# A change to a kernel

A Trainium2 kernel in raw Bass. Each change is traced through the code before it is run; then its result is given, and at the end why.

## The inputs

From the reference program:

~~~python
kernel_name = 'mk_gnn_preln_d2_gnn_r16_4a58ac'
~~~

The reference program's inputs, by name, type and shape:

~~~text
x: float32 [5000, 64]
src: int32 [165000]
dst: int32 [165000]
edge_attr_64: float32 [165000, 64]
edge_weight: float32 [165000]
L0_gnn_encW: float32 [64, 64]
L0_gnn_encb: float32 [64]
L0_gnn_eencW: float32 [64, 64]
L0_gnn_eencb: float32 [64]
L0_gnn_convW1: float32 [4, 64, 128]
L0_gnn_convb1: float32 [4, 128]
L0_gnn_convLnG: float32 [4, 128]
L0_gnn_convLnB: float32 [4, 128]
L0_gnn_convW2: float32 [4, 128, 64]
L0_gnn_convb2: float32 [4, 64]
L0_gnn_t: float32 [4]
L0_gnn_normG: float32 [4, 64]
L0_gnn_normB: float32 [4, 64]
L0_gnn_linW: float32 [64, 64]
L0_gnn_linb: float32 [64]
~~~

## The kernel

This version passes the check below. Parts that the changes do not touch are left out, as marked.

~~~python
from contextlib import ExitStack
import concourse.bass as bass
from concourse import mybir
F32 = mybir.dt.float32
BF16 = mybir.dt.bfloat16
I32 = mybir.dt.int32
ALU = mybir.AluOpType
ACT = mybir.ActivationFunctionType
AX_X = mybir.AxisListType.X
P = 128
N, D, E, L = 5000, 64, 165000, 4
D2 = 2 * D
NT = N // 125
NPAD = P * NT
K = 12
W = P * K
NW = 54
HALF = NW * W
LAST = 4
LW = NW - LAST // 2 + LAST
FULLW = LW - LAST
EPAD = 2 * HALF
GT = 4
NG = K // GT
# ... lines 25 to 35 left out
NC_CHUNK = 5
CT = NT // NC_CHUNK
MC = 10
MT = NT // MC
# ... lines 40 to 43 left out
ROWS = EPAD // W
ROWS_REAL = E // W
assert B_PARTS * K == B_REAL and NPAD == 5120 and CPART * CTILE == FLAT and ZCOLS * P * NW * L == EPAD * D
class Chain:
    def __init__(self, eng, sem, base=0):
        self.eng, self.sem, self.base, self.n = eng, sem, base, 0
    def __call__(self, ins):
        self.n += 1
        ins.then_inc(self.sem, 1)
        self.eng.wait_ge(self.sem, self.base + self.n)
def gnn(nc, x, src, dst, edge_attr, edge_weight, encW, encb, eencW, eencb, W1, b1, lnG, lnB, W2, b2,
# ... lines 55 to 58 left out
    src_tile, wgt_tile, lo_tile, hi_tile = (dram(f"{n}_tile", [EPAD]) for n in ("src", "wgt", "lo", "hi"))
# ... lines 60 to 62 left out
    h_tab = dram("h_tab", [NPAD, D])
# ... lines 64 to 67 left out
    with ExitStack() as whole:
        def sb(name, shape, dt=F32, ctx=whole):
            return ctx.enter_context(nc.sbuf_tensor(name, shape, dt))[tuple([slice(None)] * len(shape))]
        def sem(name):
            return whole.enter_context(nc.semaphore(name))
# ... lines 73 to 76 left out
        last_idx = sb("last_idx", [P, NT], I32)
        first_idx = sb("first_idx", [P, NT], I32)
        win_hot = sb("win_hot", [P, LW])
        patch_i = sb("patch_i", [P, 3], I32)
        cpen = sb("cpen", [1, 1])
        x_acc = sb("x_acc", [P, NT, D])
        xin = sb("xin", [P, NT, D])
        h_cur = sb("h_cur", [P, NT, D])
        W1s = sb("W1s", [D + 1, L, D2])
        W2s = sb("W2s", [D2, L, D])
        lnGs = sb("lnGs", [D2, L])
        lnBs = sb("lnBs", [D2, L])
        ln_eps = sb("ln_eps", [P, 1])
        b2s = sb("b2s", [P, L, D])
        nGs = sb("nGs", [P, L, D])
        nBs = sb("nBs", [P, L, D])
        ts = sb("ts", [P, L])
# ... lines 94 to 99 stand in the diff
        turn = whole.enter_context(nc.psum_tensor("turn", [P, 1024], F32))[:, :]
        ps = [bank[:, i * 512:(i + 1) * 512] for bank, count in ((zl, 3), (rx, 3), (turn, 2)) for i in range(count)]
        with ExitStack() as c:
            dflat_i = sb("dflat_i", [P, FLAT], I32, c)
# ... lines 104 to 108 left out
            row_i = sb("node_row_i", [P, P + 1], I32, c)
            row_t_i = sb("node_col_i", [P, NT], I32, c)
# ... lines 111 to 125 left out
            before = sb("before", [P, NT], F32, c)
# ... lines 127 to 143 left out
            cleared, pool_made, id_made = sem("cleared"), sem("pool_made"), sem("id_made")
            in_dst, in_par, in_x, in_enc, in_bfirst, in_cpen = (
                sem(f"in_{n}") for n in ("dst", "par", "x", "enc", "bfirst", "cpen"))
            out_tabs, out_dst, out_pen, out_h = (
                sem(f"out_{n}") for n in ("tabs", "dst", "pen", "h"))
            dst_f, pen_f, bcnt_ok, bcnt_ps, tiles_ok, cnt_ok = (
                sem(f"has_{n}") for n in ("dstf", "penf", "bcnt", "bcntps", "tiles", "cnt"))
            hots_ok, tiles_ps, end1_ok, prev_ps, before_ps = (
                sem(f"has_{n}") for n in ("hots", "tilesps", "end1", "prevps", "beforeps"))
            xnT_ps, xnT_sb, enc_ps, enc_sb = (
                sem(f"has_{n}") for n in ("xnTps", "xnTsb", "encps", "encsb"))
            g_cleared, norm_v, norm_a, norm_g = (sem(n) for n in ("g_cleared", "norm_v", "norm_a", "norm_g"))
            RG = 5
            in_rows = [sem(f"in_rows{i}") for i in range(RG)]
            set_step = sem("set_step")
            N_CLEAR = 7
            with nc.Block() as block:
# ... lines 161 to 171 stand in the diff
                    sp.wait_ge(pen_f, 1)
                    sp.dma_start(run_pen[0:EPAD].rearrange("(p i) -> p i", i=FLAT), pen[:, :]).then_inc(out_pen, 16)
                    sp.dma_start(run_pen[EPAD:EPAD + 16].unsqueeze(0), pen_end[:, :]).then_inc(out_pen, 16)
                    sp.wait_ge(out_pen, 32)
                    sp.dma_start(cpen_b[:, :], run_pen[HALF:HALF + 1].unsqueeze(0)).then_inc(in_cpen, 16)
                    for k in range(NC_CHUNK):
                        sp.wait_ge(enc_sb, k + 1)
                        sp.dma_start(h_tab.rearrange("(p t) d -> p t d", t=NT)[:, k * CT:(k + 1) * CT, :],
                                     h_cur[:, k * CT:(k + 1) * CT, :]).then_inc(out_h, 16)
                    sp.wait_ge(cleared, N_CLEAR)
                    sp.wait_ge(g_cleared, 1)
                    sp.dma_start(sums[ZROW:ZROW + P, 0:D], ones[:, 0:D]).then_inc(out_tabs, 16)
# ... lines 184 to 189 stand in the diff
                    g.dma_start(b_first_i[:, :], dst[HALF:HALF + 1].partition_broadcast(P)).then_inc(in_bfirst, 16)
                    g.iota(row_i[:, :], [[NT, P + 1]], 0, 0).then_inc(pool_made, 1)
                    g.iota(row_t_i[:, :], [[1, NT]], -NT, 0).then_inc(pool_made, 1)
                    g.iota(node_i[:, :], [[1, NT]], 0, NT).then_inc(pool_made, 1)
                    g.iota(win_i[:, 0:FULLW], [[W, FULLW]], HALF, 0).then_inc(pool_made, 1)
                    g.iota(win_i[:, FULLW:LW + 1], [[W // 2, LAST + 1]], HALF + FULLW * W, 0).then_inc(pool_made, 1)
# ... lines 196 to 208 left out
                                    ALU.mult).then_inc(norm_g, 1)
                    g.wait_ge(tiles_ok, 1)
                    g.wait_ge(out_dst, 32)
# ... lines 212 to 217 stand in the diff
                    for p0, p1 in ((0, 112), (112, N // NT)):
                        a.dma_start(h_cur[p0:p1, :, :].rearrange("p t d -> p (t d)"),
# ... lines 220 to 224 left out
                    a.dma_start(attrW[D:D2, D:D2], eencW).then_inc(in_par, 16)
                    with nc.allow_non_contiguous_dma("columns of parameters, once"):
                        a.dma_start(attrB[0:D, :], eencb.unsqueeze(1)).then_inc(in_par, 16)
                        a.dma_start(attrB[D:D2, :], eencb.unsqueeze(1)).then_inc(in_par, 16)
# ... lines 229 to 235 left out
                    for dest, v in ((nGs, normG), (nBs, normB)):
                        a.dma_start(dest[:, 0:L - 1, :].rearrange("p l d -> p (l d)"),
                                    v[1:L, :].rearrange("l d -> (l d)").partition_broadcast(P)).then_inc(in_par, 16)
                        a.dma_start(dest[:, L - 1, :], v[0, :].partition_broadcast(P)).then_inc(in_par, 16)
# ... lines 240 to 254 left out
                def _(pe):
# ... lines 256 to 295 left out
                def _(v):
# ... lines 297 to 360 left out
                    v.wait_ge(enc_sb, NC_CHUNK)
# ... lines 362 to 370 left out
                    link(v.tensor_tensor(win_hot[:, :], win_le[:, 0:LW], win_le[:, 1:LW + 1], ALU.subtract))
# ... lines 372 to 387 left out
                    link(v.tensor_copy(first_idx[:, :], before[:, :]))
                    link(v.scalar_tensor_tensor(out=cnt_t[:, :], in0=cnt_r[:, :], scalar=-1.0 - ZROW, in1=has[:, :],
# ... lines 390 to 404 stand in the diff
            u = [sb(f"u{i}", [P, W], F32, c) for i in range(2)]
            segmax = sb("segmax", [P, W], F32, c)
# ... lines 407 to 409 left out
            st_all = sb("st_all", [P, 2, 2, K, D2], F32, c)
# ... lines 411 to 413 left out
            wmax = sb("wmax", [P, LW], F32, c)
            wjunk = sb("wjunk", [P, LW], F32, c)
            wmean = sb("wmean", [P, 3, L], F32, c)
            tcur = sb("tcur", [P, 2], F32, c)
            ncur = sb("ncur", [P, 2, D], F32, c)
            lncur = sb("lncur", [D2, 2], F32, c)
            W1c = sb("W1c", [D + 1, D2], F32, c)
            W2c = sb("W2c", [D2, D], F32, c)
            prow = sb("prow", [1, 4, D2], F32, c)
# ... lines 423 to 426 left out
            ptmp = sb("ptmp", [1, 2, D], F32, c)
            pagg = sb("pagg", [1, 2, D], F32, c)
# ... lines 429 to 453 stand in the diff
                sem(n) for n in ("z_ps", "u_ok", "l_ok", "diff_ok", "ex_ok", "max_ok", "sums_ok", "back_ps", "back_sb"))
            dve_step, node_step, centre_step, den_ok, tcur_ok, gather_go = (
                sem(n) for n in ("dve_step", "node_step", "centre_step", "den_ok", "tcur_ok", "gather_go"))
            carry_ok, prow_ps, pold_in, pdiff_ok, pexp_ok, pnew_ok, patched = (
                sem(n) for n in ("carry_ok", "prow_ps", "pold_in", "pdiff_ok", "pexp_ok", "pnew_ok", "patched"))
            hin_ok, hinT_ps, hinT_sb, y_ps, ysum_ok, yroot_ok, y_ok, yT_ps, zT_sb, o_ps = (
                sem(n) for n in ("hin_ok", "hinT_ps", "hinT_sb", "y_ps", "ysum_ok", "yroot_ok", "y_ok", "yT_ps", "zT_sb",
                                 "o_ps"))
            x_ok, xsum_ok, xroot_ok, ha_ok, h_ok, tab_out = (
                sem(n) for n in ("x_ok", "xsum_ok", "xroot_ok", "ha_ok", "h_ok", "tab_out"))
            at_ps, at_sb, heads_zero, load_go = sem("at_ps"), sem("at_sb"), sem("heads_zero"), sem("load_go")
            BU = 2 * NG
            idx_last_in, feat_out = sem("idx_last_in"), [sem(f"feat_out{i}") for i in range(2)]
            FT0 = 16
            LAST_LISTS = sum(E - h * HALF - FULLW * W - s * W // 2 > 0 for s in range(LAST) for h in range(2))
            Z0, U0, L0, M0, S0, BP0, BS0, A0, D0 = DEPTH * NG, NG, 2, 2, 2, 2 * BU, BU + 1, 2, 1
            PAIRS = LW // 2
            FULL_PAIRS = FULLW // 2
            XG_LAYER = 32 * GT * FULLW // DEPTH + 32 * GT // 2 * LAST // DEPTH
# ... lines 473 to 483 left out
            with nc.Block() as block:
                @block.sync
                def _(sp):
# ... lines 487 to 494 left out
                    def load_penalties(g, w, b):
                        sp.wait_ge(max_ok, g + 1)
                        sp.wait_ge(l_ok, g + 1)
                        sp.sem_inc(load_go, 1)
# ... lines 499 to 510 left out
                    def load_small(g, s, b, first):
                        sp.wait_ge(z_ps, NG * g + NG - NG * 2 + Z0)
                        at_ = FULLW * W + s * W // 2
                        if first:
                            for h in range(2):
                                kept = min(max(E - h * HALF - at_, 0), W // 2)
                                n, begin = (kept // (K // 2), h * HALF + at_) if kept else (P, 0)
                                piece = slice(begin, begin + n * K // 2)
                                sp.dma_start(ea[b][0:n, h, 0:K // 2, :], edge_attr[piece, :].rearrange("(p k) f -> p k f", k=K // 2)
                                             ).then_inc(ea_in[b], 16)
                        else:
                            sp.dma_start(turned[b][:, :, 0:GC // 2], feat_v[FULLW + s, :, :, 0:GC // 2]).then_inc(ea_in[b], 16)
                        sp.wait_ge(max_ok, g + 1)
                        sp.wait_ge(l_ok, g + 1)
                        sp.sem_inc(load_go, 1)
                        for h in range(2):
# ... lines 527 to 537 stand in the diff
                            for h in range(2):
                                n = min(max(E - h * HALF - at_, 0), W // 2) // (K // 2)
                                if n:
                                    sp.dma_start(idx_last[0:n, s, h, :], src[h * HALF + at_:h * HALF + at_ + n * K // 2]
                                                 .rearrange("(p k) -> p k", k=K // 2)).then_inc(idx_last_in, 16)
                    halves = sums[0:EPAD, :].rearrange("(h x) c -> h x c", h=2)
                    def store_small(g, s, b):
                        sp.wait_ge(back_sb, BU * (g + 1) + BS0)
                        begin = FULLW * W + s * W // 2
                        sp.dma_start(halves[:, begin:begin + W // 2, :].rearrange("h (p k) c -> p h (k c)", k=K // 2),
                                     st[b][:, :, 0:K // 2, :].rearrange("p h k c -> p h (k c)")).then_inc(st_out[b], 16)
# ... lines 549 to 552 left out
                    head_pieces = run_head[0:EPAD, :].rearrange("(g p i) d -> g p (i d)", g=L * NW, p=P)
                    def clear(g):
                        sp.dma_start(head_pieces[g], zeros[:, :]).then_inc(heads_zero, 16)
                    def store_nodes(k):
# ... lines 557 to 578 stand in the diff
                                load(l * LW + 2 * i + 2 + b, 2 * i + 2 + b, b, first)
                                if first:
                                    keep_features(2 * i + b, b)
                                store(l * LW + 2 * i + b, 2 * i + b, b)
                                clear(l * NW + 2 * i + b)
                        for b in range(2):
                            load_small(l * LW + FULLW + b, b, b, first)
                            if first:
                                keep_features(FULLW - 2 + b, b)
                            store(l * LW + FULLW - 2 + b, FULLW - 2 + b, b)
                            clear(l * NW + FULLW - 2 + b)
                        for b in range(2):
                            load_small(l * LW + FULLW + 2 + b, 2 + b, b, first)
                            if first:
                                keep_features(FULLW + b, b, GT // 2)
                            store_small(l * LW + FULLW + b, b, b)
                            clear(l * NW + FULLW + b)
                        for b in range(2):
                            if first:
                                keep_features(FULLW + 2 + b, b, GT // 2)
                            store_small(l * LW + FULLW + 2 + b, 2 + b, b)
                        for b in range(2):
                            sp.wait_ge(st_out[b], 16 * PAIRS * (l + 1) + 32)
                        sp.dma_start(pold.rearrange("p a d -> p (a d)"), sums[bass.ds(last, 1), :]).then_inc(pold_in, 16)
                        sp.dma_start(hrow[:, :], h_tab[bass.ds(split, 1), :]).then_inc(pold_in, 16)
                        sp.wait_ge(pnew_ok, l + 1)
                        sp.dma_start(h_tab[bass.ds(split, 1), :], hnew[:, :]).then_inc(patched, 16)
                        sp.wait_ge(patched, 32 * l + 16)
                        sp.dma_start(h_cur[:, bass.ds(split_t, 1), :], h_tab.rearrange("(p t) d -> p t d", t=NT)
                                     [:, bass.ds(split_t, 1), :]).then_inc(patched, 16)
                        for b in range(2):
                            sp.wait_ge(feat_out[b], 16 * PAIRS + FT0)
                            load((l + 1) * LW + b, b, b, False)
                        for k in range(MC):
                            sp.wait_ge(h_ok, MC * l + k + 1)
                            store_nodes(k)
                    layer(0, True)
                    with sp.Fori(1, L) as l:
                        layer(l, False)
                    sp.wait_ge(tab_out, 16 * MC * L + 16)
                    sp.wait_ge(out_lists, 16 * 5)
                    sp.wait_ge(out_tabs, 16 * (2 + ACCS))
                    sp.wait_ge(heads_zero, 16 * L * NW)
                    for b in range(2):
                        sp.wait_ge(ea_in[b], 32 * PAIRS + 16 * (PAIRS * (L - 1) + 1))
                        sp.wait_ge(rp_in[b], rp_count(L, 0, GT))
                @block.gpsimd
                def _(g_):
                    def window(g, w, l, b, gt=GT, small=None):
                        if small is None:
                            g_.wait_ge(idx_ok, l * FULLW + w + 1)
                            g_.sem_inc(gather_go, 1)
                        for k in range(NG * gt):
                            if k % gt == 0:
                                g_.wait_ge(z_ps, NG * g + k // gt + 1 - NG * DEPTH + Z0)
                                g_.sem_inc(gather_go, 1)
                            for h in range(2):
# ... lines 636 to 648 stand in the diff
                            g_.wait_ge(st_out[b], 16 * PAIRS * (l + 1) + 32)
                            g_.sem_inc(gather_go, 1)
# ... lines 651 to 656 stand in the diff
                    pe.sem_inc(back_ps, BP0)
                    def forward(g, i, l, b, turn_, place, gt=GT):
                        pe.wait_ge(ea_in[b], ea_count(l, i))
                        first = isinstance(l, int)
                        for gr in range(NG if first else 0):
                            pe.wait_ge(at_sb, NG * g + gr + 1 - 2 + A0)
                            if gr == 0:
                                pe.wait_ge(back_sb, BU * (g - 1) + BS0)
                            for j in range(gt):
                                for h in range(2):
                                    ins = pe.matmul(ps[6 + (b + gr) % 2][h * D:(h + 1) * D, j * P:(j + 1) * P],
                                                    ea[b][:, h, gr * gt + j, :], ident[:, :], start=True, stop=True)
                            ins.then_inc(at_ps, 1)
                        pe.wait_ge(diff_ok, g + D0)
                        for gr in range(NG):
                            if first:
                                pe.wait_ge(at_sb, NG * g + gr + 1 + A0)
                            pe.matmul(ps[gr][:, 0:gt * P], attrW[:, :], (at if first else turned)[b][:, gr, 0:gt * P],
                                      start=True, stop=True)
                            pe.wait_ge(xg_in[place][gr], xg_count(l, turn_, gt, NG * place + gr))
# ... lines 677 to 681 left out
                    def back(g, b, gt=GT):
                        for r in range(BU):
                            gr, s_ = r % NG, r // NG
# ... lines 685 to 694 left out
                    def layer(l):
# ... lines 696 to 709 left out
                        pe.wait_ge(back_sb, BU * (g0 + LW) + BS0)
# ... lines 711 to 714 left out
                        pe.wait_ge(u_ok, NG * (g0 + LW) + U0)
                        pe.wait_ge(patched, 32 * (l + 1))
                        base = MC * l
                        for k in range(MC + 1):
# ... lines 719 to 730 left out
                            if k < MC:
# ... lines 732 to 736 left out
                            if k:
# ... lines 738 to 740 left out
                                for j in range(MT):
                                    ins = pe.matmul(ps[2][:, j * D:(j + 1) * D], zT[:, j * P:(j + 1) * P], W2c[:, :],
                                                    start=True, stop=True)
                                ins.then_inc(o_ps, 1)
                    layer(0)
                    with pe.Fori(1, L) as l:
# ... lines 747 to 753 stand in the diff
                            a.dma_start(dest[r0:r1, :], lst[r0 * W:r1 * W].rearrange("(r i) -> r i", i=W)).then_inc(in_lists, 16)
                        a.dma_start(dest[ROWS_REAL:ROWS, 0:E - whole_rows], lst[whole_rows:E].unsqueeze(0)).then_inc(in_lists, 16)
                    a.sem_inc(u_ok, U0)
                    for b in range(2):
                        a.sem_inc(feat_out[b], FT0)
                    a.sem_inc(at_sb, A0)
                    a.sem_inc(l_ok, L0)
                    a.sem_inc(back_sb, BS0)
                    for b in range(2):
                        a.sem_inc(st_out[b], 32)
                    def logits(g, i, l, b, gt=GT):
                        width = NG * gt * P
                        for gr in range(NG if isinstance(l, int) else 0):
                            a.wait_ge(z_ps, NG * (g - 1) + gr + 1 + Z0)
                            a.wait_ge(at_ps, NG * g + gr + 1)
                            if gr == 0:
                                a.wait_ge(feat_out[b], 16 * i + FT0)
                            a.activation(at[b][:, gr, 0:gt * P], ps[6 + (b + gr) % 2][:, 0:gt * P], ACT.Copy).then_inc(at_sb, 1)
# ... lines 772 to 774 left out
                        for gr in range(NG):
                            a.wait_ge(z_ps, NG * g + gr + 1 + Z0)
# ... lines 777 to 782 left out
                    def empty(g, i, l, b, gt=GT):
                        a.wait_ge(st_out[b], 16 * (l * PAIRS + i) + 32)
                        for r in range(BU):
                            gr, s_ = r % NG, r // NG
# ... lines 787 to 795 left out
                    def layer(l):
# ... lines 797 to 854 left out
                def _(v):
                    lists = idx_full.rearrange("p w h k -> p (w h k)")
                    v.wait_ge(idx_full_in, 32)
                    for b in range(DEPTH):
                        v.tensor_copy(idx[b].rearrange("p h k -> p (h k)"), lists[:, b * 2 * K:(b + 1) * 2 * K]).then_inc(idx_ok, 1)
                    v.sem_inc(max_ok, M0)
                    v.sem_inc(ha_ok, 1)
                    v.sem_inc(sums_ok, S0)
                    v.sem_inc(diff_ok, D0)
                    STEPS = 6
                    def next_lists(w, b):
                        v.tensor_copy(idx[b].rearrange("p h k -> p (h k)"), lists[:, bass.ds(w * 2 * K, 2 * K)]).then_inc(idx_ok, 1)
                    def window(g, w, i, l, b, place, width=W):
                        link = Chain(v, dve_step, g * STEPS)
                        v.wait_ge(l_ok, g + 1 + L0)
                        if width == W:
                            next_lists(w + DEPTH, place)
                        link(v.tensor_tensor_scan(rx[:, 0:width], rp[b][:, 0:width], zl[:, 0:width], carry[:, 0:1], ALU.min, ALU.max))
                        v.tensor_tensor_scan(segmax[:, 0:width][:, ::-1], rp[b][:, 1:width + 1][:, ::-1], rx[:, 0:width][:, ::-1], -BIG,
                                             ALU.min, ALU.max).then_inc(max_ok, 1)
                        v.wait_ge(max_ok, g + 1 + M0)
                        v.tensor_scalar(step[:, :], segmax[:, 0:1], carry[:, 0:1], 0.0, ALU.subtract, ALU.max)
                        v.tensor_copy(wmax[:, w:w + 1] if isinstance(w, int) else wmax[:, bass.ds(w, 1)], segmax[:, 0:1])
                        v.tensor_tensor(rx[:, 0:width], segmax[:, 0:width], zl[:, 0:width], ALU.subtract).then_inc(diff_ok, 1)
                        v.wait_ge(diff_ok, g + 1 + D0)
                        link(v.tensor_copy(carry[:, 0:1], segmax[:, width - 1:width]))
                        v.wait_ge(ex_ok, g + 1)
                        link(v.tensor_scalar(start2[:, :], carry[:, 1:3], step[:, :], None, ALU.mult))
                        v.wait_ge(back_ps, BU * (g - 1) + BP0)
                        v.tensor_tensor_scan(den[b][:, 0:width], keep[b][:, 0:width], rx[:, 0:width], start2[:, 0:1],
                                             ALU.mult, ALU.add).then_inc(den_ok, 1)
                        link(v.scalar_tensor_tensor(out=rx[:, 0:width], in0=u[b][:, 0:width], scalar=EPS, in1=rx[:, 0:width],
                                                    op0=ALU.add, op1=ALU.mult))
                        v.tensor_tensor_scan(num[b][:, 0:width], keep[b][:, 0:width], rx[:, 0:width], start2[:, 1:2],
                                             ALU.mult, ALU.add).then_inc(sums_ok, 1)
                        v.wait_ge(sums_ok, g + 1 + S0)
                        link(v.tensor_copy(carry[:, 1:2], den[b][:, width - 1:width]))
# ... lines 892 to 897 stand in the diff
                    for n, (mat, parts, width) in enumerate(((W1s, D + 1, D2), (W2s, D2, D), (b2s, P, D))):
                        mean = wmean[0:parts, n, :]
                        link(v.tensor_reduce(mean, mat[:, :, :], AX_X, ALU.add))
                        link(v.tensor_scalar(mean, mean, 1.0 / width, None, ALU.mult))
                        link(v.tensor_tensor(mat[:, :, :], mat[:, :, :], mean.unsqueeze(2).broadcast_to([parts, L, width]),
                                             ALU.subtract))
                    v.memset(hinT[D:D + 1, :], 1.0)
                    def by_edge(t):
                        return t.rearrange("r (p j) -> r p j", j=K)
                    def by_tile(t):
                        return t.rearrange("r (j p) -> r p j", j=K)
# ... lines 909 to 911 left out
                    link(v.tensor_copy(by_edge(src_t), by_tile(src_i)))
                    v.tensor_copy(by_edge(off_t), by_tile(wgt_n))
                    link(v.tensor_scalar(lo_t[:, :], src_t[:, :], 1.0 / NT, 0.5 / NT - 0.5, ALU.mult, ALU.add))
# ... lines 915 to 917 left out
                    link(v.scalar_tensor_tensor(out=hi_t[:, :], in0=lo_t[:, :], scalar=-float(NT), in1=src_t[:, :],
# ... lines 919 to 926 left out
                        else:
                            ins.then_inc(lists_ok, 1)
# ... lines 929 to 936 stand in the diff
                    v.wait_ge(lin_ok, 1)
                    v.wait_ge(idx_full_in, 16 * 6)
                    with v.Fori(0, L) as l:
# ... lines 940 to 942 left out
                        v.tensor_copy(W1c[:, :], W1s[:, bass.ds(l, 1), :].rearrange("k l m -> k (l m)"))
                        v.tensor_copy(W2c[:, :], W2s[:, bass.ds(l, 1), :].rearrange("k l m -> k (l m)"))
                        v.wait_ge(ha_ok, MC * l + 1)
                        v.tensor_copy(ncur[:, 0:1, :], nGs[:, bass.ds(l, 1), :])
                        v.tensor_copy(ncur[:, 1:2, :], nBs[:, bass.ds(l, 1), :])
                        v.tensor_copy(lncur[:, 0:1], lnGs[:, bass.ds(l, 1)])
                        v.tensor_copy(lncur[:, 1:2], lnBs[:, bass.ds(l, 1)])
                        v.tensor_tensor(x_acc[:, :, :], x_acc[:, :, :], b2s[:, bass.ds(l, 1), :].broadcast_to([P, NT, D]),
                                        ALU.add)
                        link(v.tensor_copy(tcur[:, 0:1], ts[:, bass.ds(l, 1)]))
                        v.tensor_scalar(tcur[:, 1:2], tcur[:, 0:1], EPS, None, ALU.mult).then_inc(tcur_ok, 1)
                        with v.Fori(0, FULLW // DEPTH) as i:
                            for n in range(DEPTH):
                                window(l * LW + DEPTH * i + n, DEPTH * i + n, DEPTH // 2 * i + n // 2, l, n % 2, n)
                        for s in range(LAST):
                            window(l * LW + FULLW + s, FULLW + s, FULL_PAIRS + s // 2, l, s % 2, None, W // 2)
                        v.wait_ge(dve_step, (l + 1) * LW * STEPS)
# ... lines 960 to 964 left out
                        link(v.tensor_tensor(pmax[:, :], prow[:, 0, 0:D], prow[:, 3, D:D2], ALU.max))
                        v.tensor_tensor(pdiff[:, 0, :], pmax[:, :], prow[:, 0, 0:D], ALU.subtract)
                        v.tensor_tensor(pdiff[:, 1, :], pmax[:, :], prow[:, 3, D:D2], ALU.subtract).then_inc(pdiff_ok, 1)
# ... lines 968 to 973 left out
                        link(v.reciprocal(pagg[:, :, :], pair[:, :, 0, :]))
                        link(v.tensor_tensor(pagg[:, :, :], pair[:, :, 1, :], pagg[:, :, :], ALU.mult))
# ... lines 976 to 981 stand in the diff
                                v.wait_ge(dn_in[k], dn_count(l))
                                if k > 1:
                                    v.wait_ge(hinT_ps, base + k - 1)
                                agg = hin[:, k % 2, :, :]
                                link(v.reciprocal(agg, dn[:, cs, 0:D]))
                                v.tensor_tensor(agg, dn[:, cs, D:D2], agg, ALU.mult).then_inc(hin_ok, 1)
                            if 1 < k < MC + 2:
# ... lines 989 to 992 left out
                            if 0 < k <= MC:
# ... lines 994 to 997 left out
                                v.tensor_tensor(y[:, :, :], ps[6 + (k - 1) % 2].rearrange("p (t d) -> p t d", d=D2),
                                                yinv.unsqueeze(2).broadcast_to([P, MT, D2]), ALU.mult).then_inc(y_ok, 1)
# ... lines 1000 to 1012 left out
        with ExitStack() as c:
# ... lines 1014 to 1047 left out
            fclr, ftri, ftrash, fT_ps, fT_sb, fo_ps, fo_ok, f_step, fh_ok, h2_out = (
                sem(f"f_{n}") for n in ("clr", "tri", "trash", "Tps", "Tsb", "ops", "ook", "step", "hok", "h2out"))
            fc_ok, fsum_ok, froot_ok = (sem(f"f_{n}") for n in ("centred", "sum", "root"))
            hd_in, ls_in, run_in = ([sem(f"{n}{i}") for i in range(2)] for n in ("hd_in", "ls_in", "run_in"))
            added = [sem(f"added{i}") for i in range(ACCS)]
            heads_out, hdT_ps, kept_ok, scan_ok, gh_ps, gh_sb = (
                sem(n) for n in ("heads_out", "hdT_ps", "kept_ok", "scan_ok", "gh_ps", "gh_sb"))
            eq_ok, merged_ps, v_sb, tgt_ok, m_step, scat_go, landed = (
                sem(n) for n in ("eq_ok", "merged_ps", "v_sb", "tgt_ok", "m_step", "scat_go", "landed"))
            z_ok, zsum_ps = sem("z_ok"), sem("zsum_ps")
            tab_in, tab_sum, out_ok = [sem("tab_in0"), sem("tab_in1")], sem("tab_sum"), sem("out_ok")
# ... lines 1059 to 1068 left out
            with nc.Block() as block:
                @block.sync
                def _(sp):
# ... lines 1072 to 1077 left out
                    def load_lists(w, b):
                        sp.wait_ge(scan_ok, NG * w - NG + SC0)
                        for h in range(2):
                            sp.dma_start(rp[b][h * D:(h + 1) * D, :], run_pen[bass.ds(h * HALF + w * W, W)]
                                         .partition_broadcast(D)).then_inc(run_in[b], 16)
                        sp.wait_ge(tgt_ok, w + 1)
                        sp.sem_inc(load_go, 1)
                        for h in range(2):
                            piece = bass.ds(h * HALF + w * W, W)
                            for dest, lst in ((sf, src_tile), (wl, wgt_tile), (lol, lo_tile), (hil, hi_tile)):
                                sp.dma_start(dest[b][:, h, :], lst[piece].rearrange("(p k) -> p k", k=K)).then_inc(ls_in[b], 16)
                            sp.dma_start(srcB[b][:, h, :], src_flat[bass.ds(h * HALF + w * W, W)]
                                         .partition_broadcast(P)).then_inc(ls_in[b], 16)
                    for b in range(2):
                        load_lists(b, b)
                    sp.wait_ge(fh_ok, MC)
# ... lines 1094 to 1113 left out
                    sp.dma_start(out.rearrange("(p t) d -> p (t d)", t=NT),
                                 xin[0:N // NT, :, :].rearrange("p t d -> p (t d)")).then_inc(out_ok, 16)
                    sp.wait_ge(out_ok, 16)
                @block.gpsimd
                def _(g_):
                    g_.sem_inc(landed, 1)
                    g_.iota(trash_i[:, :], [[1, 1]], TRASH, 1).then_inc(ftrash, 1)
                    g_.iota(row_i[:, :], [[1, P]], 0, 0).then_inc(ftrash, 1)
                    g_.wait_ge(fclr, 1)
                    g_.affine_select(out=tri[:, :], in_=tri[:, :], compare_op=ALU.is_gt, fill=0.0, base=0,
                                     pattern=[[-1, P]], channel_multiplier=1).then_inc(ftri, 1)
                    for t_ in range(NT):
                        if t_ % MT == 0:
                            g_.wait_ge(fh_ok, t_ // MT + 1)
                        g_.indirect_dma_start(run_head[:, :], bass.IndirectOffsetOnAxis(
                            ap=first_idx[:, t_:t_ + 1], axis=0), h_cur[:, t_, :], None).then_inc(heads_out, 16)
                    def scatter(w, b, first=False):
                        g_.wait_ge(tgt_ok, w + 1 + T0)
                        g_.sem_inc(scat_go, 1)
                        for t_ in range(ST):
                            if t_ % TB == 0:
                                g_.wait_ge(v_sb, NB * w + t_ // TB + 1 + V0)
                                g_.sem_inc(scat_go, 1)
                            i, r = t_ % ACCS, t_ // ACCS
                            if not first or r:
                                g_.wait_ge(added[i], 16 * (WRITES[i] * w + r))
                                g_.sem_inc(landed if t_ == ACCS - 1 else scat_go, 1)
                            elif t_ == ACCS - 1:
                                g_.sem_inc(landed, 1)
# ... lines 1143 to 1151 left out
                def _(pe):
                    pe.sem_inc(merged_ps, MP0)
                    pe.sem_inc(hdT_ps, HP0)
                    pe.sem_inc(gh_ps, GP0)
                    pe.sem_inc(zsum_ps, ZS0)
# ... lines 1157 to 1170 left out
                    pe.wait_ge(fo_ok, MC)
# ... lines 1172 to 1211 left out
                    def window(w, b, nxt, second):
                        for n in range(XT - 1):
                            if n < NB:
                                merge(w, b, n)
                            if n < NG - 1 and nxt is not None:
                                heads_of(w + 1, nxt, 1 - b, n + 1)
                            add_up(w, b, n)
                        if nxt is not None:
                            for g in range(NG):
                                rows_of(w + 1, 1 - b, g)
                        if second is not None:
                            heads_of(w + 2, second, b, 0)
                        add_up(w, b, XT - 1)
# ... lines 1225 to 1235 left out
                def _(a):
                    a.sem_inc(v_sb, V0)
                    a.sem_inc(gh_sb, GS0)
# ... lines 1239 to 1285 left out
                def _(v):
                    v.sem_inc(tgt_ok, T0)
                    v.sem_inc(scan_ok, SC0)
                    v.sem_inc(z_ok, Z0)
# ... lines 1290 to 1370 left out
                    def window(w, i, b, nxt):
                        link = Chain(v, m_step, (w + 1) * MS)
                        for n in range(XT):
                            spread_out(w, b, n)
                            if nxt is None:
                                continue
                            if n < NG:
                                spread(w + 1, 1 - b, n)
                            compare(w + 1, nxt, 1 - b, n, link)
                            if n == NG:
                                hots(w + 1, nxt, 1 - b, link)
                        if nxt is not None:
                            targets(w + 1, 1 - b, link)
                            assert link.n == MS, link.n
# ... lines 1385 to 1403 left out
                    for i in range(ACCS):
                        v.wait_ge(tab_in[i % 2], 16 * (i // 2 + 1))
                        v.tensor_tensor(xin[:, :, :], xin[:, :, :], tabs[i % 2][:, :, :], ALU.add).then_inc(tab_sum, 1)
# ... lines 1407 to 1429 left out
~~~

## The check

Each version is built for the chip and then run in the instruction-level simulator with its race detector on. The run must end, and the outputs must be finite and agree with the reference within bounds. A version can fail by a data race, a semaphore race, a deadlock, NaN or inf, wrong values, a read of memory that it has not written, or a refusal by the build. The simulator fills memory that was never written with NaN and refuses most reads of bytes that still belong to an earlier tile.

## Change 1, to the kernel above

~~~diff
--- before.py
+++ after.py
@@ -94,6 +94,11 @@
         linWs = sb("linWs", [D, D])
         linbs = sb("linbs", [P, D])
         stats = sb("stats", [P, 3, NT])
+        DEPTH = 4
+        idx_full = sb("idx_full", [P, FULLW + DEPTH, 2, K], I32)
+        xg = [sb("xg0", [P, K, 2, D])]
+        xg_in = [[sem(f"xg_in{i}_{gr}") for gr in range(NG)] for i in range(DEPTH)]
+        idx_full_in = sem("idx_full_in")
         zeros = sb("zeros", [P, ZCOLS])
         zl = whole.enter_context(nc.psum_tensor("zl", [P, W], F32))[:, :]
         rx = whole.enter_context(nc.psum_tensor("rx", [P, W], F32))[:, :]
@@ -161,11 +166,17 @@
                 @block.sync
                 def _(sp):
                     real = (P - 1) * FLAT
+                    def load_lists(place, w0, w1):
+                        for h in range(2):
+                            begin = h * HALF + w0 * W
+                            sp.dma_start(idx_full[:, place:place + w1 - w0, h, :], src[begin:begin + (w1 - w0) * W]
+                                         .rearrange("(w p k) -> p w k", p=P, k=K)).then_inc(idx_full_in, 16)
                     sp.wait_ge(cleared, 1)
                     for p0, p1 in ((0, 112), (112, P - 1)):
                         sp.dma_start(dflat_i[p0:p1, :], dst[p0 * FLAT:p1 * FLAT].rearrange("(p i) -> p i", i=FLAT)
                                      ).then_inc(in_dst, 16)
                     sp.dma_start(dflat_i[P - 1:P, 0:FLAT_REAL], dst[real:E].unsqueeze(0)).then_inc(in_dst, 16)
+                    load_lists(0, 0, DEPTH)
                     sp.wait_ge(dst_f, 1)
                     sp.dma_start(dst_tab[0:TILES, :].rearrange("(p j) e -> p (j e)", p=P), dflat[:, :]).then_inc(out_dst, 16)
                     sp.dma_start(dst_tab[TILES:TILES + 1, :], padrow[:, :]).then_inc(out_dst, 16)
@@ -184,6 +195,8 @@
                     sp.dma_start(sums[ZROW:ZROW + P, D:D2], zero[:, 0:D]).then_inc(out_tabs, 16)
                     for a in acc:
                         sp.dma_start(a.rearrange("(p t) d -> p (t d)", p=P), zero[:, :]).then_inc(out_tabs, 16)
+                    load_lists(DEPTH, DEPTH, FULLW)
+                    load_lists(FULLW, 0, DEPTH)
                     sp.wait_ge(out_h, 16 * NC_CHUNK)
                 @block.gpsimd
                 def _(g):
@@ -212,6 +225,12 @@
                     for t in range(NT):
                         g.indirect_dma_start(rows[:, t, :], None, dst_tab[:, :], bass.IndirectOffsetOnAxis(
                             ap=cnt_i[:, t:t + 1], axis=0)).then_inc(in_rows[t * RG // NT], 16)
+                    g.wait_ge(out_h, 16 * NC_CHUNK)
+                    g.wait_ge(idx_full_in, 32)
+                    for t in range(K):
+                        for h in range(2):
+                            g.indirect_dma_start(xg[0][:, t, h, :], None, h_tab[:, :], bass.IndirectOffsetOnAxis(
+                                ap=idx_full[:, 0, h, t:t + 1], axis=0)).then_inc(xg_in[0][t // GT], 16)
                 @block.scalar
                 def _(a):
                     a.wait_ge(cleared, 2)
@@ -390,15 +409,13 @@
                                                 op0=ALU.add, op1=ALU.mult))
                     link(v.tensor_scalar(cnt_t[:, :], cnt_t[:, :], float(ZROW), None, ALU.add))
                     link(v.tensor_copy(last_idx[:, :], cnt_t[:, :]))
-        DEPTH = 4
         with ExitStack() as c:
-            xg = [sb(f"xg{i}", [P, K, 2, D], F32, c) for i in range(DEPTH)]
+            xg += [sb(f"xg{i}", [P, K, 2, D], F32, c) for i in range(1, DEPTH)]
             ea = [sb(f"ea{i}", [P, 2, K, D], F32, c) for i in range(2)]
             at = [sb(f"at{i}", [P, NG, GC], F32, c) for i in range(2)]
             turned = [e.rearrange("p h k d -> p (h k d)").rearrange("p (g c) -> p g c", c=GC) for e in ea]
             idx = [sb(f"idx{i}", [P, 2, K], I32, c) for i in range(DEPTH)]
-            idx_full = sb("idx_full", [P, FULLW + DEPTH, 2, K], I32, c)
-            idx_ok, idx_full_in = sem("idx_ok"), sem("idx_full_in")
+            idx_ok = sem("idx_ok")
             idx_last = sb("idx_last", [P, LAST, 2, K // 2], I32, c)
             rp = [sb(f"rp{i}", [P, W + 1], BF16, c) for i in range(2)]
             keep = [sb(f"keep{i}", [P, W], BF16, c) for i in range(2)]
@@ -429,25 +446,25 @@
             hrow = sb("hrow", [1, D], F32, c)
             hnew = sb("hnew", [1, D], F32, c)
             dn = st_all.rearrange("p b h k c -> p (b h k) c")[:, 0:NT, :]
-            hin = sb("hin", [P, 2, MT, D], F32, c)
+            node_room = sb("node_room", [P, 3 * MT * P], F32, c)
+            hin = node_room[:, 0:MT * P].rearrange("p (n t d) -> p n t d", n=2, d=D)
             hinT = sb("hinT", [D + 1, MT * P], F32, c)
-            y = sb("y", [P, MT, D2], F32, c)
+            y = node_room[:, MT * P:2 * MT * P].rearrange("p (t d) -> p t d", d=D2)
             sqjunk = sb("sqjunk", [P, MT, D2], BF16, c)
             yroot = sb("yroot", [P, 2, MT], F32, c)
             xroot = sb("xroot", [P, 2, MT], F32, c)
             yinv = sb("yinv", [P, MT], F32, c)
             xinv = sb("xinv", [P, MT], F32, c)
-            zT = sb("zT", [D2, MT * P], F32, c)
+            zT = node_room[:, 2 * MT * P:3 * MT * P]
             src_i = segmax[0:ROWS, :].bitcast(I32)
             src_n = den[0][0:ROWS, :]
             wgt_n = den[1][0:ROWS, :]
-            src_t = xin.rearrange("p t d -> p (t d)")[0:ROWS, 0:W]
+            src_t = node_room[0:ROWS, 0:W]
             lo_t = num[0][0:ROWS, :]
             hi_t = num[1][0:ROWS, :]
             off_t = x_acc.rearrange("p t d -> p (t d)")[0:ROWS, 0:W]
             pads_ok, in_lists, list_step, lists_ok, out_lists, fx_in, lin_ok = (
                 sem(n) for n in ("pads_ok", "in_lists", "list_step", "lists_ok", "out_lists", "fx_in", "lin_ok"))
-            xg_in = [[sem(f"xg_in{i}_{gr}") for gr in range(NG)] for i in range(DEPTH)]
             ea_in, rp_in, st_out = (
                 [sem(f"{n}{i}") for i in range(2)] for n in ("ea_in", "rp_in", "st_out"))
             z_ps, u_ok, l_ok, diff_ok, ex_ok, max_ok, sums_ok, back_ps, back_sb = (
@@ -527,11 +544,6 @@
                             begin = h * HALF + at_
                             sp.dma_start(rp[b][h * D:(h + 1) * D, 0:W // 2 + 1], run_pen[begin:begin + W // 2 + 1]
                                          .partition_broadcast(D)).then_inc(rp_in[b], 16)
-                    def load_lists(place, w0, w1):
-                        for h in range(2):
-                            begin = h * HALF + w0 * W
-                            sp.dma_start(idx_full[:, place:place + w1 - w0, h, :], src[begin:begin + (w1 - w0) * W]
-                                         .rearrange("(w p k) -> p w k", p=P, k=K)).then_inc(idx_full_in, 16)
                     def load_small_lists():
                         for s in range(LAST):
                             at_ = FULLW * W + s * W // 2
@@ -557,22 +569,17 @@
                         sp.dma_start(h_tab.rearrange("(p t) d -> p t d", t=NT)[:, k * MT:(k + 1) * MT, :],
                                      h_cur[:, k * MT:(k + 1) * MT, :]).then_inc(tab_out, 16)
                     sp.sem_inc(tab_out, 16)
-                    load_lists(0, 0, DEPTH)
                     load(0, 0, 0, True)
                     load(1, 1, 1, True)
-                    sp.wait_ge(pads_ok, 3)
-                    load_lists(DEPTH, DEPTH, FULLW)
-                    load_lists(FULLW, 0, DEPTH)
+                    sp.wait_ge(pads_ok, 4)
                     load_small_lists()
+                    sp.dma_start(xin[0:N // NT, :, :].rearrange("p t d -> p (t d)"),
+                                 x.rearrange("(p t) d -> p (t d)", t=NT)).then_inc(fx_in, 16)
                     tiled = "(r i) -> r i"
                     sp.wait_ge(lists_ok, 1)
                     for n, (dest, lst) in enumerate(((src_flat, src_n), (src_tile, src_t), (wgt_tile, wgt_n), (lo_tile, lo_t),
                                                      (hi_tile, hi_t))):
                         sp.dma_start(dest.rearrange(tiled, i=W), lst[:, :]).then_inc(out_lists, 16)
-                    sp.wait_ge(out_lists, 16 * 5)
-                    sp.wait_ge(pads_ok, 4)
-                    sp.dma_start(xin[0:N // NT, :, :].rearrange("p t d -> p (t d)"),
-                                 x.rearrange("(p t) d -> p (t d)", t=NT)).then_inc(fx_in, 16)
                     def layer(l, first):
                         with sp.Fori(0, FULL_PAIRS - 1) as i:
                             for b in range(2):
@@ -636,13 +643,16 @@
                                 g_.indirect_dma_start(xg[b][:, k, h, :], None, h_tab[:, :], bass.IndirectOffsetOnAxis(
                                     ap=idx[b][:, h, k:k + 1] if small is None else idx_last[:, small, h, k:k + 1],
                                     axis=0)).then_inc(xg_in[b][k // gt], 16)
-                    with g_.Fori(0, L) as l:
-                        g_.wait_ge(tab_out, 16 * MC * l + 16)
-                        g_.sem_inc(gather_go, 1)
-                        g_.wait_ge(idx_last_in, 16 * LAST_LISTS)
-                        with g_.Fori(0, FULLW // DEPTH) as i:
+                    def layer(l):
+                        if not isinstance(l, int):
+                            g_.wait_ge(tab_out, 16 * MC * l + 16)
+                            g_.sem_inc(gather_go, 1)
+                        for b in range(1 if isinstance(l, int) else 0, DEPTH):
+                            window(l * LW + b, b, l, b)
+                        with g_.Fori(1, FULLW // DEPTH) as i:
                             for b in range(DEPTH):
                                 window(l * LW + DEPTH * i + b, DEPTH * i + b, l, b)
+                        g_.wait_ge(idx_last_in, 16 * LAST_LISTS)
                         for s in range(LAST):
                             window(l * LW + FULLW + s, None, l, s, GT // 2, s)
                         for b in range(2):
@@ -651,6 +661,9 @@
                         for t_ in range(NT):
                             g_.indirect_dma_start(dn[:, t_, :], None, sums[:, :], bass.IndirectOffsetOnAxis(
                                 ap=last_idx[:, t_:t_ + 1], axis=0)).then_inc(dn_in[t_ // MT], 16)
+                    layer(0)
+                    with g_.Fori(1, L) as l:
+                        layer(l)
                 @block.tensor
                 def _(pe):
                     pe.sem_inc(z_ps, Z0)
@@ -747,7 +760,7 @@
                         layer(l)
                 @block.scalar
                 def _(a):
-                    a.wait_ge(pads_ok, 3)
+                    a.wait_ge(pads_ok, 4)
                     whole_rows = ROWS_REAL * W
                     for dest, lst in ((src_i, src), (wgt_n, edge_weight)):
                         for r0, r1 in ((0, 96), (96, ROWS_REAL)):
@@ -892,6 +905,7 @@
                         link(v.tensor_copy(carry[:, 2:3], num[b][:, width - 1:width]))
                     v.memset(src_i[96:ROWS, :], 0).then_inc(pads_ok, 1)
                     v.memset(idx_last[:, :, :, :], 0).then_inc(pads_ok, 1)
+                    v.memset(xin[96:P, :, :], 0.0).then_inc(pads_ok, 1)
                     v.memset(wgt_n[96:ROWS, :], 0.0).then_inc(pads_ok, 1)
                     v.memset(ln_eps[:, :], LN_EPS)
                     link = Chain(v, centre_step)
@@ -929,8 +943,6 @@
                     PER_LAYER = 9 + MC * 4
                     v.wait_ge(lists_ok, 1)
                     v.memset(x_acc[:, :, :], 0.0)
-                    v.wait_ge(out_lists, 16 * 5)
-                    v.memset(xin[96:P, :, :], 0.0).then_inc(pads_ok, 1)
                     v.wait_ge(fx_in, 16)
                     v.tensor_tensor(xin[:, :, :], xin[:, :, :], linbs.unsqueeze(1).broadcast_to([P, NT, D]), ALU.add
                                     ).then_inc(lin_ok, 1)
@@ -976,6 +988,7 @@
                         link(v.tensor_tensor(pagg[:, 0, :], pagg[:, 0, :], pagg[:, 1, :], ALU.subtract))
                         v.tensor_tensor(hnew[:, :], hrow[:, :], pagg[:, 0, :], ALU.add).then_inc(pnew_ok, 1)
                         base = MC * l
+                        v.wait_ge(out_lists, 16 * 5)
                         for k in range(MC + 3):
                             if k < MC:
                                 cs = slice(k * MT, (k + 1) * MT)
~~~

### Trace

1. Hunks in order.
   - Whole scope: `DEPTH`, `idx_full`, `xg0`, `xg_in` and `idx_full_in` are created at kernel level.
   - Block 1 sync: `load_lists` is defined. `load_lists(0, 0, DEPTH)` is issued after the `dst` loads, and two more calls come before the `out_h` wait.
   - Block 1 gpsimd: waits on `out_h` and `idx_full_in`, then 24 gathers into `xg[0]`.
   - Block 2 buffers: `xg1..3` stay local. `hin`, `y` and `zT` become views of `node_room`, and `src_t` moves from `xin` to `node_room`.
   - Block 2 sync: list loads removed, `pads_ok` wait 3 becomes 4, the `xin` load moves before `lists_ok`, and the `out_lists` wait goes.
   - Block 2 gpsimd: `layer(0)` is peeled and skips window 0.
   - Block 2 scalar: `pads_ok` wait becomes 4.
   - Block 2 vector: the `xin` memset moves to the start, and the `out_lists` wait moves ahead of the node loop.

2. Constants. NT = 40, W = 1536, HALF = 82944, EPAD = 165888, ROWS = 108, LW = 56, FULLW = 52, NG = 3, MT = 4, MC = 10. `node_room` has 3·4·128 = 1536 floats, exactly W, so `src_t` overlays `hin`, `y` and `zT` on rows 0 to 107. `hin` needs 2·4·64 = 512, `y` needs 4·128 = 512 and `zT` needs 512, so the views fit.

3. Can a node write reach `node_room` while a list store still reads `src_t`? Five stores increment `out_lists` by 16 each, to 80. Vector waits `v.wait_ge(out_lists, 16 * 5)` before the loop whose `link(v.reciprocal(agg, dn[:, cs, 0:D]))` writes `hin`. `y` is written later by the same engine, and `zT` depends on `y` through the transpose (`yT_ps`, `zT_sb`). The writer of `zT` is in omitted lines, but its data come from `y`. That overlay is ordered, and repeats of the wait in later layers pass on a final value.

4. `pads_ok`: vector increments for `src_i`, `idx_last`, `xin[96:P]` and `wgt_n`, four in all. Scalar and sync wait for 4, so `wgt_n` is covered for scalar, and `idx_last` and `xin` for sync. The `x` load covers partitions 0 to 124 and the memset 96 to 127; the memset is first by the wait. Vector's `fx_in` wait of 16 has its single DMA, issued before sync blocks on `lists_ok`. Vector gives `pads_ok` before it needs `in_lists`, so there is no cycle.

5. Does the early `xin` load collide with `src_t`? `src_t` no longer lives in `xin`, and `off_t` is in `x_acc`. The memset of `x_acc` still follows `v.wait_ge(lists_ok, 1)`. No collision appears in the printed lines.

6. Gather of window 0. The source `h_tab` is written by five DMAs on `out_h`, and gpsimd waits for 80, which is their total. The destination `xg[0]` is a whole-kernel tensor, so no local buffer of block 1 overlies it. Each group gets 4·2 gathers, 128 counts, in `xg_in[0][gr]`, the same amount as `window` would have given. `layer(0)` starts at b = 1, then i = 1 gives window 4 in place 0 behind `z_ps`. With l = 0 the `tab_out` wait is skipped, but block 1 waited for `out_h`. The gather count agrees.

7. Index bounds. The last full window of half 1 ends at 82944 + 52·1536 = 162816, below 165000. Places 0..3, 4..51 and 52..55 fit the 56 slots.

8. Now the counts of `idx_full_in`. Each `load_lists` makes two DMAs (h = 0, 1) of 16. Call them A1, A2 (places 0..3), B1, B2 (places 4..51), C1, C2 (places 52..55). The total is 96, and vector's later `v.wait_ge(idx_full_in, 16 * 6)` matches. The partial waits are gpsimd's new `g.wait_ge(idx_full_in, 32)` in block 1 and vector's `v.wait_ge(idx_full_in, 32)` in block 2. What keeps B1 from counting toward them?

9. In the old code, B1 was issued after `sp.wait_ge(pads_ok, 3)`. Vector raises `pads_ok` only after it has passed `v.wait_ge(idx_full_in, 32)` and copied the first four lists. So at the partial wait only A1 and A2 could have contributed. That wait guarded the semaphore as well as the pads, and the new placement drops the guard.

10. In the new code sync issues A1 and A2, then waits on `dst_f`, `pen_f`, `out_pen` ≥ 32, `enc_sb` up to 5, `cleared` ≥ 7 and `g_cleared` ≥ 1, stores the tables, and issues B1, B2, C1, C2. None of the printed waits is on `idx_full_in`. Gpsimd reaches its wait of 32 only after `out_h` ≥ 80, and sync's own `out_h` wait stands after the B and C loads. Nothing makes sync hold B1 until gpsimd has passed 32.

11. By hand: were A2 still in flight when B1 is issued, with A1 at 16 and A2 at 10, six of B1's engine increments would bring the value to 32. Does the common sync queue exclude this? The Trainium skill's DMA page says completion is not FIFO per issuing engine, and that two DMAs in flight on one semaphore can fill each other's count. The long gap in time orders nothing by itself.

12. Correction to step 11's reach: could some omitted line order A2 before B1? Omitted lines of block 1 could do so with a wait on `idx_full_in` by an engine that sync then waits for. The semaphore is newly usable there, and the diff adds only gpsimd's wait, which has no increment back to sync. No such link through `idx_full_in` exists.

13. The block boundary does not wait for B and C before the second partial wait. Sync ends block 1 with `sp.wait_ge(out_h, 16 * NC_CHUNK)`, so B and C may still be in flight when vector waits for 32 in block 2. At gpsimd's wait, too, B and C may be in flight.

14. Space. `idx_full` (56·24·4 = 5376 bytes) and `xg0` (12·2·64·4 = 6144 bytes) now also sit in the first and third scopes, 11520 bytes more there. The second scope is unchanged in those, and `node_room` equals what it replaces. The totals of scopes 1 and 3 cannot be formed from printed lines. They remain a smaller risk.

15. Weighing. The overlay, the `xin` move and the peeled window hold. The count of 32 on a semaphore with six DMAs, four of them unordered with the waiters, is the doubt that remains, and is first met in block 1 at gpsimd's wait. The forecast is a semaphore race on `idx_full_in`.

Verdict before the run: it fails with a semaphore race (chance of passing: 10 in 100).

### Result

The version failed with a data race.

~~~text
RaceCondition: Single-core race (core 0)
WRITE(den0) without proper synchronization with prior op READ(den0) that updates out_lists to 16, but this WRITE only waited on out_lists >= 0. The prior op is SDMA packets on HWDGE queue of SP (qSPDynamicHW) engines 0,1,2,3,4,5,6,7,8,9,10,11 (#40 on engine 0).
Prior Instruction I-734 :  SP DMACopy wait:S[lists_ok]>=1 out=[dt.float32@src_flat_set:[[1536, 108], [1, 1536]]] in=[dt.float32@den0_set:[[1536, 108], [1, 1536]]] queue=qSPDynamicHW mode=Copy oob_is_err=True cce_op=AluOpType.bypass single_packet=False ant_dge_precooked=True  update:S[out_lists]+=16
Current Instruction I-7278 : DVE TensorScalarPtr wait:S[back_ps]>=R[DVE_tmp_7275] out=[dt.float32@den0_set:[[1536, 128], [1, 1536]]] in=[dt.bfloat16@keep0_set:[[1536, 128], [1, 1536]], dt.float32@start2_set:[[2, 128], [1, 1]], dt.float32@rx_set:[[1536, 128], [1, 1536]]] op0=AluOpType.mult reverse0=False op1=AluOpType.add reverse1=False apply_transpose=False is_tensor_scalar_addr=False is_scalar_tensor_tensor=True is_tensor_tensor_scan=True negate_second_output=False  update:S[den_ok]++1
~~~

## Trying a fix

Vector's I-7278 writes `den0` while sync's I-734 may still be reading it for `src_flat`; the writer has waited only for `out_lists` >= 0. `src_n` is a view of `den[0]`, `wgt_n` of `den[1]`, and `lo_t` and `hi_t` of `num[0]` and `num[1]`. Moving `v.wait_ge(out_lists, 16 * 5)` behind the windows leaves their scans unguarded. Step 3 checked only `src_t` in `node_room`. All five stores, count 80, must finish before window 0; one wait before vector's `Fori` covers both `den`, both `num` and `node_room`, and replaces the later one. Separately, steps 8 to 13 show B1 not ordered after the waits for 32 on `idx_full_in`; sync must wait for 32 before issuing B1.

~~~diff
--- before.py
+++ after.py
@@ -196,4 +196,5 @@
                     for a in acc:
                         sp.dma_start(a.rearrange("(p t) d -> p (t d)", p=P), zero[:, :]).then_inc(out_tabs, 16)
+                    sp.wait_ge(idx_full_in, 32)
                     load_lists(DEPTH, DEPTH, FULLW)
                     load_lists(FULLW, 0, DEPTH)
@@ -949,4 +950,5 @@
                     v.wait_ge(lin_ok, 1)
                     v.wait_ge(idx_full_in, 16 * 6)
+                    v.wait_ge(out_lists, 16 * 5)
                     with v.Fori(0, L) as l:
                         link = Chain(v, node_step, l * PER_LAYER)
@@ -989,5 +991,4 @@
                         v.tensor_tensor(hnew[:, :], hrow[:, :], pagg[:, 0, :], ALU.add).then_inc(pnew_ok, 1)
                         base = MC * l
-                        v.wait_ge(out_lists, 16 * 5)
                         for k in range(MC + 3):
                             if k < MC:
~~~

Every window and node write by vector now follows 80 on `out_lists`. Sync issues all five stores before its layer code, so the wait closes no cycle. Sync's wait for 32 counts only A1 and A2, which it issued earlier, and places B and C after them. Buffers are unchanged. What remains is a fault in left-out lines that the first report hid, such as a consumer of `gather_go` or a reuse of `xin`; that risk is modest. Chance of passing: 85 in 100.

The patched version passed the check.

The run confirms that the three edits together pass; the patched version was not run on a chip. The `out_lists` wait cures the race. It also holds back window 0's earlier scans, which write neither `den` nor `num`; it could stand just before the `den` scan instead. That all five stores must finish before window 0 is therefore too strong: each must finish before the next write to its own source, and in the printed lines `node_room`, which holds `src_t`, is next written in the node loop. No run tested the `idx_full_in` wait alone, and "must wait" is too strong: sync's wait for `out_pen` >= 32, behind a later store on the same queue and engines, already shows that A1 and A2 have landed, and a separate semaphore for A1 and A2 would also do.

## Why change 1 failed

A compute engine may overwrite a DMA's source only once the DMA has read it; the Trainium skill's DMA page makes the full semaphore count the available ordering. Before the change, vector took that count ahead of its layer loop. `lists_ok` only lets the stores start, and `fx_in` belongs to the `x` load. On a chip, `src_flat`, `wgt_tile`, `lo_tile` and `hi_tile` could receive softmax sums; no run shows how often.

The trace in hindsight. What step 3 says of `node_room` holds, but it asked too little: only whether a node write could reach `node_room` while a store reads `src_t`. The moved wait guarded five sources, and four of them live elsewhere, as the printed aliases show. Step 1 noted the move, but no step listed what ran between the old place and the new one.

Steps 8 to 13 found that `idx_full_in` lost its old guard, but the Trainium skill's DMA page's hazard of two DMAs in flight on one semaphore does not arise between A and B: sync's wait for `out_pen` >= 32, behind a later store on the same queue and engines, already holds B1 behind A1 and A2. It is not the fault that the failing run reported. The patched version restores a guard, but no run shows that the check needs it. Step 15's forecast of a semaphore race was not borne out by that run.

To carry over. When a wait on stores is moved later, list every buffer those stores read, aliases included, and check each write to any of them between the old place and the new one, on the waiting engine and on any engine that took its order from that wait.
